# A change to a kernel

A Trainium2 kernel in Tile for eight cores. Each change is traced through the code before it is run; then its result is given, and at the end why.

## The reference

~~~python
import numpy as np
import jax
import jax.numpy as jnp
def _softmax(x, axis=-1):
    return jax.nn.softmax(x, axis=axis)
def _gelu(x):
    return jax.nn.gelu(x, approximate=True)
def _silu(x):
    return jax.nn.silu(x)
def _sigmoid(x):
    return jax.nn.sigmoid(x)
def _layernorm(x, axis=-1, eps=1e-05):
    m = jnp.mean(x, axis=axis, keepdims=True)
    v = jnp.var(x, axis=axis, keepdims=True)
    return (x - m) / jnp.sqrt(v + eps)
def _scatter_add(tgt, idx, src, axis=0):
    return tgt.at[idx].add(src)
def _segment_sum(src, seg, n):
    return jax.ops.segment_sum(src, seg, n)
kernel_name = 'mk_seq_preln_d1_jaxref_r8_7d34bc'
def setup_float32(seed: int=0):
    np.random.seed(seed)
    _w = jnp.asarray
    def _L0_attn_setup():
        import jax, jax.numpy as jnp
        import numpy as np
        key = jax.random.key(0)
        k1, k2, k3 = jax.random.split(key, 3)
        N, S, D = (8, 256, 128)
        x = jax.random.normal(k1, (N, S, D), dtype=jnp.float32)
        std = np.sqrt(2.0 / D).astype(np.float32)
        w_lhs = jax.random.normal(k2, (1, 1, D), dtype=jnp.float32) * std
        w_rhs = jax.random.normal(k3, (1, 1, D), dtype=jnp.float32) * std
        return {'x': x, 'w_lhs': w_lhs, 'w_rhs': w_rhs}
    _L0_attn_in = _L0_attn_setup()
    def _L0_ffn_setup():
        import math
        import jax, jax.numpy as jnp
        import numpy as np
        TOP_K = 2
        _GELU_C = math.sqrt(2.0 / math.pi)
        def gelu_new(x):
            return 0.5 * x * (1.0 + jnp.tanh(_GELU_C * (x + 0.044715 * x * x * x)))
        key = jax.random.key(0)
        ks = jax.random.split(key, 6)
        B, T, C, E, H = (2, 256, 128, 8, 512)
        s_in = 1.0 / math.sqrt(C)
        s_hid = 1.0 / math.sqrt(H)
        return {'x': jax.random.normal(ks[0], (B, T, C), dtype=jnp.float32), 'router_w': jax.random.normal(ks[1], (E, C), dtype=jnp.float32) * s_in, 'w_fc': jax.random.normal(ks[2], (E, C, H), dtype=jnp.float32) * s_in, 'b_fc': jax.random.normal(ks[3], (E, H), dtype=jnp.float32) * 0.02, 'w_proj': jax.random.normal(ks[4], (E, H, C), dtype=jnp.float32) * s_hid, 'b_proj': jax.random.normal(ks[5], (E, C), dtype=jnp.float32) * 0.02}
    _L0_ffn_in = _L0_ffn_setup()
    _d = {'L0_attn_x': _L0_attn_in['x'], 'L0_attn_w_lhs': _L0_attn_in['w_lhs'], 'L0_attn_w_rhs': _L0_attn_in['w_rhs'], 'L0_ffn_router_w': _L0_ffn_in['router_w'], 'L0_ffn_w_fc': _L0_ffn_in['w_fc'], 'L0_ffn_b_fc': _L0_ffn_in['b_fc'], 'L0_ffn_w_proj': _L0_ffn_in['w_proj'], 'L0_ffn_b_proj': _L0_ffn_in['b_proj']}
    _x0 = _d['L0_attn_x']
    _d['L0_attn_x'] = jax.random.normal(jax.random.fold_in(jax.random.key(0), 1), (4, 1024, 128), dtype=_x0.dtype)
    del _x0
    return _d
def reference_float32(L0_attn_x, L0_attn_w_lhs, L0_attn_w_rhs, L0_ffn_router_w, L0_ffn_w_fc, L0_ffn_b_fc, L0_ffn_w_proj, L0_ffn_b_proj):
    def _L0_attn_ref(x, w_lhs, w_rhs):
        import jax, jax.numpy as jnp
        import numpy as np
        lhs = x * w_lhs
        rhs = x * w_rhs
        scores = jnp.einsum('nsd,ntd->nst', lhs, rhs)
        attn = jax.nn.softmax(scores, axis=2)
        return jnp.einsum('nst,ntd->nsd', attn, x)
    def _L0_ffn_ref(x, router_w, w_fc, b_fc, w_proj, b_proj):
        import math
        import jax, jax.numpy as jnp
        import numpy as np
        TOP_K = 2
        _GELU_C = math.sqrt(2.0 / math.pi)
        def gelu_new(x):
            return 0.5 * x * (1.0 + jnp.tanh(_GELU_C * (x + 0.044715 * x * x * x)))
        B, T, C = x.shape
        E = router_w.shape[0]
        N = B * T
        xf = x.reshape(N, C)
        logits = xf @ router_w.T
        probs = jax.nn.softmax(logits, axis=-1)
        topk_probs, topk_idx = jax.lax.top_k(probs, TOP_K)
        topk_probs = topk_probs / jnp.sum(topk_probs, axis=-1, keepdims=True)
        combine = jnp.zeros((N, E), dtype=x.dtype).at[jnp.arange(N)[:, None], topk_idx].add(topk_probs)
        h = gelu_new(jnp.einsum('nc,ech->neh', xf, w_fc) + b_fc)
        out = jnp.einsum('neh,ehc->nec', h, w_proj) + b_proj
        y = jnp.einsum('nec,ne->nc', out, combine)
        return y.reshape(B, T, C)
    x = L0_attn_x
    x = x + _L0_attn_ref(_layernorm(x, axis=-1), L0_attn_w_lhs, L0_attn_w_rhs)
    x = x + _L0_ffn_ref(_layernorm(x, axis=-1), L0_ffn_router_w, L0_ffn_w_fc, L0_ffn_b_fc, L0_ffn_w_proj, L0_ffn_b_proj)
    return x
_drawn_inputs = setup_float32
def setup_float32(seed=0):
    import zlib
    import numpy as np
    out = dict(_drawn_inputs(seed))
    spreads = {}
    factors = {'L0_ffn_b_fc': 6.116, 'L0_ffn_b_proj': 4.093}
    for name, (base, spread) in spreads.items():
        noise = np.random.default_rng([zlib.crc32(name.encode()), seed]).standard_normal(out[name].shape)
        drawn = base * np.exp(spread * noise) if base else spread * noise
        out[name] = jnp.asarray(drawn.astype(out[name].dtype))
    for name, factor in factors.items():
        out[name] = (out[name] * factor).astype(out[name].dtype)
    return out
def setup_inputs():
    return {k: jnp.asarray(v).astype(jnp.bfloat16) for k, v in setup_float32(0).items()}
def reference(**inputs):
    out = reference_float32(**{k: v.astype(jnp.float32) for k, v in inputs.items()})
    return jax.tree.map(lambda v: v.astype(jnp.bfloat16), out)
~~~

## The kernel

This version passes the check below.

~~~python
from contextlib import ExitStack
import concourse.bass as bass
from concourse import mybir
from concourse.masks import make_identity
F32 = mybir.dt.float32
BF = mybir.dt.bfloat16
ACT = mybir.ActivationFunctionType
ALU = mybir.AluOpType
ET = mybir.EngineType
PSUM = bass.MemoryType.PSUM
AXX = mybir.AxisListType.X
def input_shard_spec():
    return {"L0_attn_x": (("core_a", "core_b"), None, None)}
def kernel(tc, ins, outs):
    nc = tc.nc
    x = ins["L0_attn_x"]
    wl, wr = ins["L0_attn_w_lhs"], ins["L0_attn_w_rhs"]
    rw = ins["L0_ffn_router_w"]
    wfc, bfc = ins["L0_ffn_w_fc"], ins["L0_ffn_b_fc"]
    wpj, bpj = ins["L0_ffn_w_proj"], ins["L0_ffn_b_proj"]
    out = outs[0]
    with tc.tile_pool(name="sb", bufs=1) as sb, tc.tile_pool(name="wk", bufs=3) as wk, \
         tc.tile_pool(name="psB", bufs=2, space=PSUM) as psB, \
         tc.tile_pool(name="psC", bufs=2, space=PSUM) as psC, \
         ExitStack() as ffn_pools, ExitStack() as attn_pools, \
         tc.manual_schedule(engines={ET.PE, ET.Activation, ET.DVE, ET.SP, ET.Pool}):
        S = lambda shape, dt, name: sb.tile(shape, dt, name=name)
        psA = attn_pools.enter_context(tc.tile_pool(name="psA", bufs=4, space=PSUM))
        warm = S([128, 512], BF, "warm")
        nc.vector.memset(warm[:], 0.0)
        pw0 = psA.tile([128, 512], F32, name="pw0", tag="a")
        def warmup(n, w=512):
            for _ in range(n):
                nc.tensor.matmul(pw0[:, 0:w], lhsT=warm[:, 0:128], rhs=warm[:, 0:w], start=True, stop=True)
        warmup(5)
        xs = S([128, 2, 256], BF, "xs")
        xs2 = [S([128, 2, 128], BF, f"xs2{j}") for j in range(2)]
        xv = x.rearrange("n (h t) d -> (n h) t d", h=2)
        nc.sync.dma_start(out=xs[:], in_=xv[:, 0:256, :].rearrange("h (p j) d -> p h (j d)", j=2))
        nc.sync.dma_start(out=xs2[0][:], in_=xv[:, 256:384, :].rearrange("h p d -> p h d"))
        nc.scalar.dma_start(out=xs2[1][:], in_=xv[:, 384:512, :].rearrange("h p d -> p h d"))
        wlr = S([128, 2], BF, "wlr")
        nc.scalar.dma_start(out=wlr[:, 0:1], in_=wl.rearrange("a b d -> d (a b)"))
        nc.scalar.dma_start(out=wlr[:, 1:2], in_=wr.rearrange("a b d -> d (a b)"))
        nc.scalar.preload_act_table_set("natural_log_exp_and_others")
        w1r = S([128, 8, 512], BF, "w1r")
        w1b = S([128, 8, 512], BF, "w1b")
        w1 = S([128, 8, 512], BF, "w1")
        w2 = S([128, 8, 4, 128], BF, "w2")
        bps = S([8, 128], BF, "bps")
        wfcv = wfc.rearrange("e c h -> c e h")
        for q in range(2):
            es = slice(4 * q, 4 * q + 4)
            nc.sync.dma_start(out=w1r[1:128, es, :], in_=wfcv[1:128, es, :])
            nc.sync.dma_start(out=w1b[1:128, es, :], in_=wfcv[0:1, es, :].broadcast_to([127, 4, 512]))
        nc.sync.dma_start(out=w2[:], in_=wpj.rearrange("e (p j) c -> p e j c", j=4))
        nc.sync.dma_start(out=bps[:], in_=bpj[:, :])
        rws = S([8, 128], BF, "rws")
        nc.gpsimd.dma_start(out=rws[:], in_=rw[:, :])
        wrow = S([1, 2, 128], BF, "wrow")
        nc.gpsimd.dma_start(out=w1b[0:1].rearrange("p e h -> p (e h)"), in_=warm[0:8, :])
        nc.gpsimd.dma_start(out=w1r[0:1], in_=bfc.rearrange("(a e) h -> a e h", a=1))
        nc.sync.dma_start(out=wrow[:, 0, :], in_=wl.rearrange("a b d -> a (b d)"))
        nc.sync.dma_start(out=wrow[:, 1, :], in_=wr.rearrange("a b d -> a (b d)"))
        own = nc.vector.snap(nc.vector.partition_id() % 2)
        wprod = S([1, 128], F32, "wprod")
        wmax = S([1, 1], F32, "wmax")
        flag = S([1, 1], mybir.dt.int32, "flag")
        guard_engines = [ET.PE, ET.Activation, ET.DVE, ET.Pool, ET.SP]
        guard_regs = nc.alloc_registers("guard", engines=guard_engines)
        def guard_flag():
            nc.vector.tensor_tensor(wprod[:], wrow[:, 0, :], wrow[:, 1, :], op=ALU.mult)
            nc.vector.tensor_reduce(wmax[:], wprod[:], axis=AXX, op=ALU.max, apply_absolute_value=True)
            nc.vector.tensor_scalar(flag[:], wmax[:], 128.0, 60.0, op0=ALU.mult, op1=ALU.is_gt)
        def guard_load(*engines):
            for e in engines:
                nc.engines[e].reg_load(guard_regs[e], flag[0:1, 0:1])
        ident = S([128, 128], BF, "ident")
        make_identity(nc, ident[:])
        center = S([128, 128], BF, "center")
        nc.gpsimd.tensor_scalar(center[:], ident[:], 1.0 / 128, None, op0=ALU.subtract)
        mhalf = S([128, 8], F32, "mhalf")
        nc.gpsimd.memset(mhalf[:], -0.5)
        iot = S([128, 8], F32, "iot")
        nc.gpsimd.iota(iot[:], pattern=[[1, 8]], base=0, channel_multiplier=0, allow_small_or_imprecise_dtypes=True)
        xn = S([128, 8, 146], BF, "xn")
        nc.gpsimd.memset(xn[:, :, 128:129], 1.0)
        eps = S([128, 1], F32, "eps")
        nc.gpsimd.memset(eps[:], 1e-5)
        xn2 = S([128, 4, 128], BF, "xn2")
        nc.gpsimd.memset(xn2[:, :, 0:1], 1.0)
        wcol = S([128, 1], F32, "wcol")
        nc.gpsimd.tensor_tensor(wcol[:], wlr[:, 0:1], wlr[:, 1:2], op=ALU.mult)
        st = S([128, 8, 6], F32, "st")
        mv = S([128, 8, 2], F32, "mv")
        rstd = S([128, 8], F32, "rstd")
        kT = S([128, 8, 128], BF, "kT")
        qT = S([128, 512], BF, "qT")
        def src(k):
            half = own if k < 4 else 1 - own
            j = k % 4
            if j > 1:
                return xs2[j - 2][:, bass.ds(half, 1), :].rearrange("p a d -> p (a d)")
            return xs[:, bass.ds(half, 1), 128 * j:128 * j + 128].rearrange("p a d -> p (a d)")
        def rstd_act(r, v):
            nc.scalar.activation(r, v, ACT.Ln, bias=eps[:, 0:1])
            nc.scalar.activation(r, r, ACT.Exp, scale=-0.5)
        def bn(lo, hi):
            for k in range(lo, hi):
                nc.vector.bn_stats(st[:, k, :], src(k))
        def aggr(lo, hi):
            for k in range(lo, hi):
                nc.vector.bn_aggr(mv[:, k, :], st[:, k, :])
        def norm(k):
            nc.vector.tensor_scalar(xn[:, k, 0:128], src(k), mv[:, k, 0:1], rstd[:, k:k + 1],
                                    op0=ALU.subtract, op1=ALU.mult)
        pxT = psA.tile([128, 8, 128], BF, name="pxT", tag="a")
        xT = S([128, 8, 128], BF, "xT")
        rwT = S([128, 8], BF, "rwT")
        rwf = S([128, 8], F32, "rwf")
        rwp = S([128, 2, 8], BF, "rwp")
        L0 = S([128, 4, 8], F32, "L0")
        def x_T(js):
            for h in range(2):
                for j in js:
                    nc.tensor.transpose(pxT[:, 4 * h + j, :], xs2[j - 2][:, h, :] if j > 1 else xs[:, h, 128 * j:128 * j + 128], ident[:])
        def router_rows(lhs, out):
            for q in range(2):
                nc.tensor.matmul(out, lhsT=lhs, rhs=rwp[:, q, :], start=(q == 0), stop=(q == 1))
        def xn_pair(lo, hi, p):
            nc.vector.tensor_copy(xn[:, lo:hi, 129:137], p)
        def xn_pair_lo(lo, hi, p):
            nc.vector.tensor_tensor(xn[:, lo:hi, 137:145], p, xn[:, lo:hi, 129:137], op=ALU.subtract)
        x_T((0, 1))
        prw = psB.tile([128, 8], BF, name="prw", tag="b")
        nc.tensor.transpose(prw[:], rws[:], ident[0:8, 0:8])
        warmup(1)
        x_T((2, 3))
        warmup(1)
        bn(0, 2)
        bn(4, 5)
        bn(3, 4)
        bn(2, 3)
        aggr(0, 4)
        rstd_act(rstd[:, 0:4], mv[:, 0:4, 1])
        nc.scalar.activation(xT[:], pxT[:], ACT.Copy)
        bn(5, 7)
        nc.vector.tensor_copy(rwT[:], prw[:])
        prc = psB.tile([128, 8], F32, name="prc", tag="b")
        nc.tensor.matmul(prc[:], lhsT=center[:], rhs=rwT[:], start=True, stop=True)
        warmup(1, 256)
        nc.scalar.activation(rwf[:], prc[:], ACT.Copy)
        nc.gpsimd.tensor_copy(rwp[:, 0, :], rwf[:])
        nc.gpsimd.tensor_tensor(rwp[:, 1, :], rwf[:], rwp[:, 0, :], op=ALU.subtract)
        pt0 = [psC.tile([128, 2, 128], BF, name=f"pt0{i}", tag="c") for i in range(2)]
        for k in range(4):
            norm(k)
            nc.tensor.transpose(pt0[k // 2][:, k % 2, :], xn[:, k, 0:128], ident[:])
            if k < 3:
                warmup(1, 128)
        warmup(2, 256)
        nc.vector.tensor_copy(kT[:, 0:2, :], pt0[0][:])
        aggr(4, 7)
        rstd_act(rstd[:, 4:7], mv[:, 4:7, 1])
        nc.vector.tensor_copy(kT[:, 2:4, :], pt0[1][:])
        pr0 = psC.tile([128, 12, 8], F32, name="pr0", tag="c")
        for k in range(4):
            router_rows(kT[:, k, :], pr0[:, k, :])
        bn(7, 8)
        nc.vector.tensor_scalar(qT[:], kT[:, 0:4, :].rearrange("p a b -> p (a b)"), wcol[:, 0:1], None, op0=ALU.mult)
        aggr(7, 8)
        rstd_act(rstd[:, 7:8], mv[:, 7:8, 1])
        ex = [S([128, 8, 256], BF, f"ex{h}") for h in range(2)]
        av01 = [psB.tile([128, 145], F32, name=f"av{h}", tag="b") for h in range(2)]
        av = {0: av01[0][:], 1: av01[1][:]}
        def scores(s, g):
            sc = psA.tile([128, 4, 128], F32, name="sc", tag="a")
            for i in range(4):
                nc.tensor.matmul(sc[:, i, :], lhsT=kT[:, 4 * g + i, :], rhs=qT[:, s * 128:(s + 1) * 128],
                                 start=True, stop=True)
            return sc
        def exps(s, g, sc):
            nc.scalar.activation(ex[s // 2][:, 4 * g:4 * g + 4, (s % 2) * 128:(s % 2) * 128 + 128], sc[:], ACT.Exp)
        def avmm(s, g):
            for t in range(4 * g, 4 * g + 4):
                nc.tensor.matmul(av[s], lhsT=ex[s // 2][:, t, (s % 2) * 128:(s % 2) * 128 + 128],
                                 rhs=xn[:, t, 0:145], start=(t == 0), stop=(t == 7))
        x1 = S([128, 4, 128], F32, "x1")
        rl = S([128, 4], F32, "rl")
        st2 = S([128, 4, 6], F32, "st2")
        mv2 = S([128, 4, 2], F32, "mv2")
        rs2 = S([128, 4], F32, "rs2")
        hT = S([128, 4, 128], BF, "hT")
        lg = S([128, 4, 8], F32, "lg")
        def recip(s):
            nc.vector.reciprocal(rl[:, s:s + 1], av[s][:, 128:129])
        def add1(s):
            nc.vector.scalar_tensor_tensor(x1[:, s, :], in0=av[s][:, 0:128], scalar=rl[:, s:s + 1],
                                           in1=src(s), op0=ALU.mult, op1=ALU.add)
        def lgA(s):
            nc.vector.scalar_tensor_tensor(lg[:, s, :], in0=av[s][:, 129:137], scalar=rl[:, s:s + 1],
                                           in1=L0[:, s, :], op0=ALU.mult, op1=ALU.add)
        def lgB(s):
            nc.vector.scalar_tensor_tensor(lg[:, s, :], in0=av[s][:, 137:145], scalar=rl[:, s:s + 1],
                                           in1=lg[:, s, :], op0=ALU.mult, op1=ALU.add)
        def bn2(s):
            nc.vector.bn_stats(st2[:, s, :], x1[:, s, :])
        def ag2(s):
            nc.vector.bn_aggr(mv2[:, s, :], st2[:, s, :])
        def rstd2(lo, hi):
            hs = slice(lo, hi)
            nc.gpsimd.tensor_scalar(rs2[:, hs], mv2[:, hs, 1], 1e-5, None, op0=ALU.add)
            nc.gpsimd.tensor_tensor(rs2[:, hs], rs2[:, hs], mhalf[:, hs], op=ALU.pow)
        def ln2(eng, lo, hi):
            for s in range(lo, hi):
                eng.tensor_scalar(xn2[:, s, 1:128], x1[:, s, 1:128], mv2[:, s, 0:1], rs2[:, s:s + 1],
                                        op0=ALU.subtract, op1=ALU.mult)
        def ln2T(lo, hi):
            pt = psB.tile([128, hi - lo, 128], BF, name="pt2", tag="b")
            for s in range(lo, hi):
                nc.tensor.transpose(pt[:, s - lo, :], xn2[:, s, :], ident[:])
            return pt
        def ln2Tc(lo, hi, pt):
            nc.vector.tensor_copy(hT[:, lo:hi, :], pt[:])
        top = S([128, 4, 8], F32, "top")
        tix = S([128, 4, 8], mybir.dt.uint32, "tix")
        tif = S([128, 4, 2], F32, "tif")
        dl = S([128, 4, 1], F32, "dl")
        th = S([128, 4, 1], F32, "th")
        w12 = S([128, 4, 2], F32, "w12")
        r1 = S([128, 4, 8], F32, "r1")
        r2 = S([128, 4, 8], F32, "r2")
        hsum = S([128, 4, 8], F32, "hsum")
        hdif = S([128, 4, 8], F32, "hdif")
        cmb = S([128, 4, 8], F32, "cmb")
        acc = S([128, 4, 128], F32, "acc")
        acc2 = S([128, 2, 128], F32, "acc2")
        xb = S([128, 4, 128], F32, "xb")
        cmbb = S([128, 4, 8], BF, "cmbb")
        cT = S([8, 4, 128], BF, "cT")
        def router_max(lo, hi):
            for s in range(lo, hi):
                nc.vector.max(top[:, s, :], lg[:, s, :])
        def router_idx(lo, hi):
            hs = slice(lo, hi)
            for s in range(lo, hi):
                nc.vector.max_index(tix[:, s, :], top[:, s, :], lg[:, s, :])
            nc.vector.tensor_tensor(dl[:, hs, 0], top[:, hs, 0], top[:, hs, 1], op=ALU.subtract)
        def router_if(lo, hi):
            nc.vector.tensor_copy(tif[:, lo:hi, :], tix[:, lo:hi, 0:2])
        def router_dl(lo, hi):
            nc.vector.tensor_tensor(dl[:, lo:hi, 0], dl[:, lo:hi, 0], rs2[:, lo:hi], op=ALU.mult)
        def router_th(lo, hi):
            nc.scalar.activation(th[:, lo:hi, :], dl[:, lo:hi, :], ACT.Tanh, scale=0.5)
        def router_m1(s):
            for q, r in ((0, r1), (1, r2)):
                nc.vector.tensor_scalar(r[:, s, :], iot[:], tif[:, s, q:q + 1], 0.5, op0=ALU.is_equal, op1=ALU.mult)
            nc.vector.tensor_tensor(hsum[:, s, :], r1[:, s, :], r2[:, s, :], op=ALU.add)
            nc.vector.tensor_tensor(hdif[:, s, :], r1[:, s, :], r2[:, s, :], op=ALU.subtract)
        def router_c1(s):
            nc.vector.scalar_tensor_tensor(cmb[:, s, :], in0=hdif[:, s, :], scalar=th[:, s, :], in1=hsum[:, s, :],
                                           op0=ALU.mult, op1=ALU.add)
        def router_m(lo, hi):
            hs = slice(lo, hi)
            n = hi - lo
            for q, r in ((0, r1), (1, r2)):
                nc.vector.tensor_tensor(r[:, hs, :], iot[:].rearrange("p (a e) -> p a e", a=1).broadcast_to([128, n, 8]),
                                        tif[:, hs, q:q + 1].broadcast_to([128, n, 8]), op=ALU.is_equal)
        def router_c(lo, hi, eng=nc.vector):
            hs = slice(lo, hi)
            n = hi - lo
            for q, sg in ((0, 0.5), (1, -0.5)):
                eng.tensor_scalar(w12[:, hs, q:q + 1], th[:, hs, :], sg, 0.5, op0=ALU.mult, op1=ALU.add)
            for q, r in ((0, r1), (1, r2)):
                eng.tensor_tensor(r[:, hs, :], r[:, hs, :], w12[:, hs, q:q + 1].broadcast_to([128, n, 8]), op=ALU.mult)
            eng.tensor_tensor(cmb[:, hs, :], r1[:, hs, :], r2[:, hs, :], op=ALU.add)
        def comb_T(lo, hi, eng=nc.vector):
            pct = psC.tile([8, hi - lo, 128], BF, name="pct", tag="c")
            for s in range(lo, hi):
                nc.tensor.transpose(pct[:, s - lo, :], cmbb[:, s, :], ident[:])
            eng.tensor_copy(cT[:, lo:hi, :], pct[:])
        def bias2(lo, hi, eng=nc.vector):
            pbp = psC.tile([128, hi - lo, 128], F32, name="pbp", tag="c")
            for s in range(lo, hi):
                nc.tensor.matmul(pbp[:, s - lo, :], lhsT=cT[:, s, :], rhs=bps[:], start=True, stop=True)
            for s in (2, 0):
                eng.tensor_tensor(xb[:, s:s + 2, :], pbp[:, s:s + 2, :], x1[:, s:s + 2, :], op=ALU.add)
        def fold(eng, lo, hi):
            for e in range(lo, hi):
                eng.tensor_tensor(w1[:, e, :], w1r[:, e, :], w1b[:, e, :], op=ALU.subtract)
        fold(nc.gpsimd, 2, 4)
        sc0 = [scores(k, 0) for k in range(4)]
        for k in range(4):
            exps(k, 0, sc0[k])
        for k in range(4, 8):
            norm(k)
        xn_pair(0, 4, pr0[:, 0:4, :])
        pt1 = psC.tile([128, 4, 128], BF, name="pt1", tag="c")
        for k in range(4, 8):
            nc.tensor.transpose(pt1[:, k - 4, :], xn[:, k, 0:128], ident[:])
        xn_pair_lo(0, 4, pr0[:, 0:4, :])
        for k in range(8):
            router_rows(xT[:, k, :], pr0[:, 4 + k, :])
        nc.vector.tensor_copy(kT[:, 4:8, :], pt1[:])
        fold(nc.vector, 0, 1)
        nc.vector.tensor_copy(L0[:].rearrange("p (a k) e -> p a k e", a=1),
                              pr0[:, 4:12, :].rearrange("p (h k) e -> p h k e", h=2)[:, bass.ds(own, 1)])
        sc1 = [scores(0, 1)]
        pr1 = psC.tile([128, 4, 8], F32, name="pr1", tag="c")
        for k in range(4):
            router_rows(kT[:, 4 + k, :], pr1[:, k, :])
        sc1.append(scores(1, 1))
        avmm(0, 0)
        fold(nc.vector, 1, 2)
        xn_pair(4, 8, pr1[:])
        xn_pair_lo(4, 8, pr1[:])
        exps(0, 1, sc1[0])
        sc1.append(scores(2, 1))
        exps(1, 1, sc1[1])
        avmm(0, 1)
        exps(2, 1, sc1[2])
        sc1.append(scores(3, 1))
        exps(3, 1, sc1[3])
        fold(nc.gpsimd, 4, 6)
        fold(nc.gpsimd, 6, 7)
        avmm(1, 0)
        avmm(1, 1)
        av23 = psC.tile([128, 2, 145], F32, name="av23", tag="c")
        for s in (2, 3):
            av[s] = av23[:, s - 2, :]
        y0 = S([128, 128], F32, "y0")
        epl = S([128, 1], F32, "epl")
        nc.vector.scalar_tensor_tensor(y0[:], in0=src(0), scalar=av[0][:, 128:129], in1=av[0][:, 0:128],
                                       op0=ALU.mult, op1=ALU.add)
        nc.vector.tensor_scalar(epl[:], av[0][:, 128:129], av[0][:, 128:129], 1e-5, op0=ALU.mult, op1=ALU.mult)
        nc.vector.bn_stats(st2[:, 0, :], y0[:])
        nc.vector.scalar_tensor_tensor(lg[:, 0, :], in0=L0[:, 0, :], scalar=av[0][:, 128:129],
                                       in1=av[0][:, 129:137], op0=ALU.mult, op1=ALU.add)
        ag2(0)
        recip(0)
        nc.scalar.activation(rs2[:, 0:1], mv2[:, 0:1, 1], ACT.Ln, bias=epl[:, 0:1])
        nc.scalar.activation(rs2[:, 0:1], rs2[:, 0:1], ACT.Exp, scale=-0.5)
        nc.scalar.preload_act_table(ACT.Gelu_apprx_tanh)
        nc.vector.tensor_tensor(lg[:, 0, :], lg[:, 0, :], av[0][:, 137:145], op=ALU.add)
        recip(1)
        add1(1)
        router_max(0, 1)
        avmm(2, 0)
        avmm(2, 1)
        avmm(3, 0)
        avmm(3, 1)
        nc.vector.tensor_scalar(xn2[:, 0, 1:128], y0[:, 1:128], mv2[:, 0, 0:1], rs2[:, 0:1], op0=ALU.subtract, op1=ALU.mult)
        pt0_ = ln2T(0, 1)
        bn2(1)
        ln2Tc(0, 1, pt0_)
        ag2(1)
        fold(nc.vector, 7, 8)
        lgA(1)
        router_idx(0, 1)
        rstd2(1, 2)
        ln2(nc.gpsimd, 1, 2)
        nc.gpsimd.tensor_scalar(x1[:, 0, :], y0[:], rl[:, 0:1], None, op0=ALU.mult)
        lgB(1)
        router_dl(0, 1)
        router_if(0, 1)
        nc.vector.reciprocal(rl[:, 2:4], av23[:, :, 128])
        router_m1(0)
        add1(2)
        add1(3)
        hb = {}
        p2s = []
        attn_pools.close()
        psP = ffn_pools.enter_context(tc.tile_pool(name="psP", bufs=4, space=PSUM, reuse_waits="tile"))
        def ffn1(s, e):
            p1 = psP.tile([128, 4, 128], F32, name="p1", tag="p")
            hh = wk.tile([128, 4, 128], BF, name="hh", bufs=6)
            hb[s, e] = hh
            for j in range(4):
                nc.tensor.matmul(p1[:, j, :], lhsT=w1[:, e, j:512:4], rhs=hT[:, s, :], start=True, stop=True)
            nc.scalar.activation(hh[:], p1[:], ACT.Gelu_apprx_tanh)
        def ffn2(s, e, dst, pool):
            hh = hb.pop((s, e))
            if s < 2 and e % 2:
                p2 = p2s.pop()
            else:
                p2 = pool.tile([128, 2, 128], F32, name="p2", tag="b" if pool is psB else "c")
            for j in range(4):
                nc.tensor.matmul(p2[:, e % 2, :], lhsT=hh[:, j, :], rhs=w2[:, e, j, :], start=(j == 0), stop=(j == 3))
            if s < 2 and e % 2 == 0:
                p2s.append(p2)
                return
            for k in ((e - 1, e) if s < 2 else (e,)):
                a = (acc2 if s < 2 and k % 2 else acc)[:, s, :]
                if s < 2 and k < 2:
                    nc.vector.tensor_scalar(a, p2[:, k % 2, :], cmb[:, s, k:k + 1], None, op0=ALU.mult)
                else:
                    nc.vector.scalar_tensor_tensor(dst if k == 7 and s > 1 else a, in0=p2[:, k % 2, :], scalar=cmb[:, s, k:k + 1],
                                                   in1=xb[:, s, :] if k == 0 else a, op0=ALU.mult, op1=ALU.add)
        def finish(s, dst, eng=nc.vector):
            eng.tensor_tensor(acc[:, s, :], acc[:, s, :], xb[:, s, :], op=ALU.add)
            eng.tensor_tensor(dst, acc[:, s, :], acc2[:, s, :], op=ALU.add)
        ov = out.rearrange("n (h t) d -> (n h) t d", h=2)
        ov01 = ov[:, 0:256, :].rearrange("r (p j) d -> p r (j d)", j=2)
        mine = [S([128, n * 128], BF, f"mine{c}") for c, n in enumerate((2, 1, 1))]
        every = [S([128, 8, 256], BF, "every0"), S([64, 8, 2, 128], BF, "every1"), S([64, 8, 2, 128], BF, "every2")]
        final = [mine[0][:, 0:128], mine[0][:, 128:256], mine[1][:], mine[2][:]]
        with tc.collective(replica_groups=[list(range(8))], shared_outs=[e[:] for e in every], sems=3) as cc:
            def exchange(c):
                if c == 0:
                    cc.remote_dma_broadcast_einops(every[c][:], mine[c][:], remote_sem=cc.sems[c], repeat="R p f -> S p R f")
                else:
                    cc.remote_dma_broadcast_einops(every[c][:], mine[c][:], remote_sem=cc.sems[c],
                                                   repeat="R (q t) f -> S q R t f", sizes={"t": 2})
            last = S([128, 1], BF, "last")
            def store(c, eng=nc.sync):
                cc.wait_inc(cc.sems[c], 16, acquire=[every[c][:]])
                if c == 0:
                    nc.sync.dma_start(out=ov01, in_=every[c][:])
                else:
                    j = 128 * c + 128
                    eng.dma_start(out=ov[:, j:j + 128, :].rearrange("r (q t) d -> q r (t d)", t=2),
                                      in_=every[c].rearrange("q r t d -> q r (t d)"))
            steps = [(s, e) for s in range(4) for e in range(8)]
            issued = 0
            def ahead(n):
                nonlocal issued
                while issued < min(n, len(steps)):
                    ffn1(*steps[issued])
                    issued += 1
            ahead(1)
            router_th(0, 1)
            router_c1(0)
            ahead(4)
            nc.vector.tensor_tensor(lg[:, 2:4, :], av23[:, :, 129:137], rl[:, 2:4].rearrange("p (s a) -> p s a", a=1).broadcast_to([128, 2, 8]), op=ALU.mult)
            bn2(2)
            nc.vector.tensor_tensor(r1[:, 2:4, :], av23[:, :, 137:145], rl[:, 2:4].rearrange("p (s a) -> p s a", a=1).broadcast_to([128, 2, 8]), op=ALU.mult)
            for i, (s, e) in enumerate(steps):
                ahead(i + (4 if i < 14 else 3))
                ffn2(s, e, final[s], psC if (i // 2 if s < 2 else i) % 2 else psB)
                if i == 0:
                    nc.vector.tensor_tensor(lg[:, 2:4, :], lg[:, 2:4, :], L0[:, 2:4, :], op=ALU.add)
                    bn2(3)
                    ag2(2)
                    nc.vector.tensor_tensor(lg[:, 2:4, :], lg[:, 2:4, :], r1[:, 2:4, :], op=ALU.add)
                    ag2(3)
                    rstd2(2, 4)
                if i == 1:
                    router_max(1, 4)
                if i == 2:
                    pt1_ = ln2T(1, 2)
                    ln2Tc(1, 2, pt1_)
                    router_idx(1, 4)
                if i == 3:
                    router_if(1, 4)
                    router_dl(1, 4)
                    ln2(nc.gpsimd, 2, 3)
                if i == 4:
                    router_m(1, 4)
                    router_th(1, 4)
                    router_c(1, 4, nc.gpsimd)
                    nc.gpsimd.tensor_copy(cmbb[:], cmb[:])
                    ln2(nc.gpsimd, 3, 4)
                if i == 13:
                    comb_T(0, 4)
                if i == 9:
                    pt2_ = ln2T(2, 4)
                    ln2Tc(2, 4, pt2_)
                if i == 15:
                    bias2(0, 4)
                if i == 16:
                    for k in range(2):
                        finish(k, final[k], nc.gpsimd)
                    exchange(0)
                    store(0)
                if i == 20:
                    guard_flag()
                if i == 23:
                    exchange(1)
                    guard_load(ET.Pool, ET.SP)
                if i == 31:
                    exchange(2)
                    nc.scalar.activation(last[:], final[3][:, 0:1], ACT.Copy)
                    store(1, nc.scalar)
                    store(2)
        guard_load(ET.PE, ET.Activation, ET.DVE)
        def stable():
            nc.scalar.preload_act_table_set("natural_log_exp_and_others")
            mx = S([128, 4], F32, "mx")
            er = S([128, 1024], BF, "er")
            for s in range(4):
                rows = [psP.tile([128, 512], F32, name="row", tag="p") for _ in range(2)]
                for g in range(2):
                    nc.tensor.matmul(rows[g][:], lhsT=qT[:, s * 128:(s + 1) * 128],
                                     rhs=kT[:, 4 * g:4 * g + 4, :].rearrange("p a b -> p (a b)"), start=True, stop=True)
                    nc.vector.tensor_reduce(mx[:, g:g + 1], rows[g][:], axis=AXX, op=ALU.max)
                nc.vector.tensor_tensor(mx[:, 2:3], mx[:, 0:1], mx[:, 1:2], op=ALU.max)
                nc.vector.tensor_scalar(mx[:, 3:4], mx[:, 2:3], -1.0, None, op0=ALU.mult)
                for g in range(2):
                    nc.scalar.activation(er[:, 512 * g:512 * g + 512], rows[g][:], ACT.Exp, bias=mx[:, 3:4])
                for g in range(2):
                    pe_ = psC.tile([128, 4, 128], BF, name="pe_", tag="c")
                    for i in range(4):
                        t = 4 * g + i
                        nc.tensor.transpose(pe_[:, i, :], er[:, t * 128:(t + 1) * 128], ident[:])
                    nc.vector.tensor_copy(ex[s // 2][:, 4 * g:4 * g + 4, (s % 2) * 128:(s % 2) * 128 + 128], pe_[:])
                avs = psB.tile([128, 145], F32, name="avs", tag="b")
                av[s] = avs[:]
                avmm(s, 0)
                avmm(s, 1)
                recip(s)
                add1(s)
                lgA(s)
                bn2(s)
                lgB(s)
                ag2(s)
            rstd_act(rs2[:], mv2[:, :, 1])
            nc.scalar.preload_act_table(ACT.Gelu_apprx_tanh)
            ln2(nc.vector, 0, 4)
            ln2Tc(0, 4, ln2T(0, 4))
            router_max(0, 4)
            router_idx(0, 4)
            router_if(0, 4)
            router_dl(0, 4)
            router_m(0, 4)
            router_th(0, 4)
            router_c(0, 4)
            nc.vector.tensor_copy(cmbb[:], cmb[:])
            comb_T(0, 4)
            bias2(0, 4)
            mine_s = S([128, 4, 128], BF, "mine_s")
            every_s = S([128, 8, 512], BF, "every_s")
            with tc.collective(replica_groups=[list(range(8))], shared_outs=[every_s[:]], sems=1) as cs:
                for s in range(4):
                    for e in range(8):
                        ffn1(s, e)
                        ffn2(s, e, mine_s[:, s, :], psB)
                    if s < 2:
                        finish(s, mine_s[:, s, :])
                cs.remote_dma_broadcast_einops(every_s[:], mine_s.rearrange("p a b -> p (a b)"),
                                               remote_sem=cs.sems[0], repeat="R p f -> S p R f")
                cs.wait_inc(cs.sems[0], 16, acquire=[every_s[:]])
                nc.sync.dma_start(out=ov01, in_=every_s[:, :, 0:256])
                for j in (256, 384):
                    nc.sync.dma_start(out=ov[:, j:j + 128, :].rearrange("r p d -> p r d"), in_=every_s[:, :, j:j + 128])
        unsafe = bass.RuntimeValue.of_register_unchecked(guard_regs, min_val=0, max_val=1)
        with tc.If(unsafe != 0, preferred_fallthrough_block=False):
            stable()
~~~

## The check

Each version is built for the chip and then run in the instruction-level simulator with its race detector on. The run must end, and the outputs must be finite and agree with the reference within bounds. A version can fail by a data race, a semaphore race, a deadlock, NaN or inf, wrong values, a read of memory that it has not written, or a refusal by the build. The simulator fills memory that was never written with NaN and refuses most reads of bytes that still belong to an earlier tile. Tile gives a tile its slot at its first write; tiles of one tag take their slots in the order in which the code first writes them, while other ready work may be reordered; a deadlock over slots is found when the kernel is built. The race detector takes semaphore waits and drains, with what follows from them, as order. Queue order serves between TensorE's matmuls and transposes, except in the row-tile case below; on another engine it does not order a compute instruction's write after an earlier compute instruction's read, whatever the distance. It also counts as data races, when nothing orders them, two engines on one PSUM bank and 32-partition quadrant, reads included; two matmuls from different row tiles of one tiling mode into one bank and quadrant; and two Pool instructions in which different Q7 cores both read or both write the same 16 partitions, the cores being counted from each operand's start partition. A wait on an engine's compute instruction covers its earlier compute instructions. Most reads of SBUF or PSUM bytes last written under another tensor's name are refused, padding included.

## Change 1, to the kernel above

~~~diff
--- before.py
+++ after.py
@@ -47,14 +47,16 @@
         w1b = S([128, 8, 512], BF, "w1b")
         w1 = S([128, 8, 512], BF, "w1")
         w2 = S([128, 8, 4, 128], BF, "w2")
-        bps = S([8, 128], BF, "bps")
+        bps = S([128, 4, 128], BF, "bps")
+        nc.vector.memset(bps[:], 0.0)
         wfcv = wfc.rearrange("e c h -> c e h")
         for q in range(2):
             es = slice(4 * q, 4 * q + 4)
             nc.sync.dma_start(out=w1r[1:128, es, :], in_=wfcv[1:128, es, :])
             nc.sync.dma_start(out=w1b[1:128, es, :], in_=wfcv[0:1, es, :].broadcast_to([127, 4, 512]))
         nc.sync.dma_start(out=w2[:], in_=wpj.rearrange("e (p j) c -> p e j c", j=4))
-        nc.sync.dma_start(out=bps[:], in_=bpj[:, :])
+        for s in range(4):
+            nc.sync.dma_start(out=bps[8 * s:8 * s + 8, s, :], in_=bpj[:, :])
         rws = S([8, 128], BF, "rws")
         nc.gpsimd.dma_start(out=rws[:], in_=rw[:, :])
         wrow = S([1, 2, 128], BF, "wrow")
@@ -89,6 +91,8 @@
         nc.gpsimd.memset(eps[:], 1e-5)
         xn2 = S([128, 4, 128], BF, "xn2")
         nc.gpsimd.memset(xn2[:, :, 0:1], 1.0)
+        cmbb = S([128, 128], BF, "cmbb")
+        nc.gpsimd.memset(cmbb[:], 0.0)
         wcol = S([128, 1], F32, "wcol")
         nc.gpsimd.tensor_tensor(wcol[:], wlr[:, 0:1], wlr[:, 1:2], op=ALU.mult)
         st = S([128, 8, 6], F32, "st")
@@ -236,8 +240,7 @@
         acc = S([128, 4, 128], F32, "acc")
         acc2 = S([128, 2, 128], F32, "acc2")
         xb = S([128, 4, 128], F32, "xb")
-        cmbb = S([128, 4, 8], BF, "cmbb")
-        cT = S([8, 4, 128], BF, "cT")
+        cT = S([128, 128], BF, "cT")
         def router_max(lo, hi):
             for s in range(lo, hi):
                 nc.vector.max(top[:, s, :], lg[:, s, :])
@@ -274,17 +277,16 @@
             for q, r in ((0, r1), (1, r2)):
                 eng.tensor_tensor(r[:, hs, :], r[:, hs, :], w12[:, hs, q:q + 1].broadcast_to([128, n, 8]), op=ALU.mult)
             eng.tensor_tensor(cmb[:, hs, :], r1[:, hs, :], r2[:, hs, :], op=ALU.add)
-        def comb_T(lo, hi, eng=nc.vector):
-            pct = psC.tile([8, hi - lo, 128], BF, name="pct", tag="c")
-            for s in range(lo, hi):
-                nc.tensor.transpose(pct[:, s - lo, :], cmbb[:, s, :], ident[:])
-            eng.tensor_copy(cT[:, lo:hi, :], pct[:])
-        def bias2(lo, hi, eng=nc.vector):
-            pbp = psC.tile([128, hi - lo, 128], F32, name="pbp", tag="c")
-            for s in range(lo, hi):
-                nc.tensor.matmul(pbp[:, s - lo, :], lhsT=cT[:, s, :], rhs=bps[:], start=True, stop=True)
+        def comb_T():
+            pct = psC.tile([128, 128], BF, name="pct", tag="c")
+            nc.tensor.transpose(pct[:], cmbb[:], ident[:])
+            nc.vector.tensor_copy(cT[:], pct[:])
+        def bias2():
+            pbp = psC.tile([128, 4, 128], F32, name="pbp", tag="c")
+            nc.tensor.matmul(pbp[:].rearrange("p s c -> p (s c)"), lhsT=cT[:], rhs=bps[:].rearrange("p s c -> p (s c)"),
+                             start=True, stop=True)
             for s in (2, 0):
-                eng.tensor_tensor(xb[:, s:s + 2, :], pbp[:, s:s + 2, :], x1[:, s:s + 2, :], op=ALU.add)
+                nc.vector.tensor_tensor(xb[:, s:s + 2, :], pbp[:, s:s + 2, :], x1[:, s:s + 2, :], op=ALU.add)
         def fold(eng, lo, hi):
             for e in range(lo, hi):
                 eng.tensor_tensor(w1[:, e, :], w1r[:, e, :], w1b[:, e, :], op=ALU.subtract)
@@ -359,7 +361,6 @@
         router_idx(0, 1)
         rstd2(1, 2)
         ln2(nc.gpsimd, 1, 2)
-        nc.gpsimd.tensor_scalar(x1[:, 0, :], y0[:], rl[:, 0:1], None, op0=ALU.mult)
         lgB(1)
         router_dl(0, 1)
         router_if(0, 1)
@@ -412,14 +413,16 @@
                     cc.remote_dma_broadcast_einops(every[c][:], mine[c][:], remote_sem=cc.sems[c],
                                                    repeat="R (q t) f -> S q R t f", sizes={"t": 2})
             last = S([128, 1], BF, "last")
-            def store(c, eng=nc.sync):
+            def store(c, eng=()):
                 cc.wait_inc(cc.sems[c], 16, acquire=[every[c][:]])
                 if c == 0:
                     nc.sync.dma_start(out=ov01, in_=every[c][:])
                 else:
                     j = 128 * c + 128
-                    eng.dma_start(out=ov[:, j:j + 128, :].rearrange("r (q t) d -> q r (t d)", t=2),
-                                      in_=every[c].rearrange("q r t d -> q r (t d)"))
+                    o = ov[:, j:j + 128, :].rearrange("r (q t) d -> q r (t d)", t=2)
+                    v = every[c].rearrange("q r t d -> q r (t d)")
+                    for e, r in zip(eng, (slice(0, 4), slice(4, 8))):
+                        e.dma_start(out=o[:, r, :], in_=v[:, r, :])
             steps = [(s, e) for s in range(4) for e in range(8)]
             issued = 0
             def ahead(n):
@@ -458,15 +461,16 @@
                     router_m(1, 4)
                     router_th(1, 4)
                     router_c(1, 4, nc.gpsimd)
-                    nc.gpsimd.tensor_copy(cmbb[:], cmb[:])
+                    nc.gpsimd.tensor_copy(cmbb[:, 0:32], cmb[:].rearrange("p s e -> p (s e)"))
                     ln2(nc.gpsimd, 3, 4)
+                    nc.gpsimd.tensor_scalar(x1[:, 0, :], y0[:], rl[:, 0:1], None, op0=ALU.mult)
                 if i == 13:
-                    comb_T(0, 4)
-                if i == 9:
+                    comb_T()
+                if i == 11:
                     pt2_ = ln2T(2, 4)
                     ln2Tc(2, 4, pt2_)
                 if i == 15:
-                    bias2(0, 4)
+                    bias2()
                 if i == 16:
                     for k in range(2):
                         finish(k, final[k], nc.gpsimd)
@@ -480,8 +484,8 @@
                 if i == 31:
                     exchange(2)
                     nc.scalar.activation(last[:], final[3][:, 0:1], ACT.Copy)
-                    store(1, nc.scalar)
-                    store(2)
+                    store(1, (nc.scalar, nc.scalar))
+                    store(2, (nc.sync, nc.scalar))
         guard_load(ET.PE, ET.Activation, ET.DVE)
         def stable():
             nc.scalar.preload_act_table_set("natural_log_exp_and_others")
@@ -524,9 +528,9 @@
             router_m(0, 4)
             router_th(0, 4)
             router_c(0, 4)
-            nc.vector.tensor_copy(cmbb[:], cmb[:])
-            comb_T(0, 4)
-            bias2(0, 4)
+            nc.vector.tensor_copy(cmbb[:, 0:32], cmb[:].rearrange("p s e -> p (s e)"))
+            comb_T()
+            bias2()
             mine_s = S([128, 4, 128], BF, "mine_s")
             every_s = S([128, 8, 512], BF, "every_s")
             with tc.collective(replica_groups=[list(range(8))], shared_outs=[every_s[:]], sems=1) as cs:
~~~

### Trace

1. The diff, hunk by hunk.
 - `bps` goes from `[8, 128]` to `[128, 4, 128]` BF. A DVE memset is added, and four SP DMAs into `bps[8 * s:8 * s + 8, s, :]` replace one.
 - `cmbb` becomes `[128, 128]`, declared earlier, with a Pool memset.
 - `cT` becomes `[128, 128]`.
 - `comb_T` uses one transpose into `pct` `[128, 128]` BF. `bias2` uses one matmul into `pbp` `[128, 4, 128]` F32. Both stay on psC tag "c".
 - The Pool write of `x1[:, 0, :]` leaves the attention tail.
 - `store` takes a tuple of engines and splits `r` into 0:4 and 4:8.
 - At i == 4, the copy goes to `cmbb[:, 0:32]` and the `x1[:, 0, :]` write arrives. `ln2T(2, 4)` moves from i == 9 to i == 11.
 - The i == 31 stores use (scalar, scalar) and (sync, scalar).
 - `stable()` uses the new helpers.

2. `bps` bytes. Does anything read `bps` rows that were never written? `nc.vector.memset(bps[:], 0.0)` covers all 128 partitions × 512 elements. The DMAs then cover rows 0–7 of block 0, 8–15 of block 1, and so on to 24–31 of block 3. They are mutually disjoint. Each overlaps the memset, so the tracked write-after-write puts a semaphore between DVE and SP. A plain DMA copy may start at any partition, and each source is `bpj[:, :]` = [8, 128], matching the destination. Every byte is written under the name `bps`.

3. `cmbb` bytes. The Pool memset writes 128 × 128. At i == 4, Pool copies `cmb[:].rearrange("p s e -> p (s e)")` (4 × 8 = 32 columns) into `cmbb[:, 0:32]`. Both Pool writes start at partition 0, so the same Q7 core serves the same 16 partitions in each. The Trainium skill's GPSIMD page warns only where a different core touched the partitions in the previous instruction; the overlap is also a tracked dependency. Inputs: `cmb[:, 0, :]` comes from DVE `router_c1(0)`, which stands before the loop, and `cmb[:, 1:4, :]` from Pool `router_c(1, 4, nc.gpsimd)` just above. Columns 32–127 stay zero.

4. Is the merged arithmetic right? The transpose gives `pct[k, t] = cmbb[t, k]`, so row k = 8s + e holds cmb[t, s, e].
 - k = 0 is (s 0, e 0), k = 13 is (1, 5), k = 31 is (3, 7), and rows 32–127 are zero.
 - The matmul computes sum over k of cT[k, t] · bps[k, (s c)]. For s = 1 only rows 8–15 have nonzero `bps`, giving sum over e of cmb[t, 1, e] · b_proj[e, c].
 - That is the old per-s product. The added terms are 0 × 0 or a finite combine weight × 0, so no NaN enters.

5. Legality of the new PE operands. The transpose output is BF like its input, 256 bytes per partition in unit steps with an even run. The matmul's moving operand is 128 × 512 BF, and its output is 512 fp32 = 2048 bytes, exactly one bank. The PSUM page's limit is one bank, so it fits. `start=True, stop=True` stands on a single matmul, so no second group shares the zero region. `pct` is copied by DVE to SBUF `cT`, with a tracked wait before and after. DVE then reads one PSUM input, `pbp`, with `x1` from SBUF.

6. Slots of psC and psB around the move. For s < 2, `(i // 2) % 2` picks the pool on even i: i = 8 → psB, i = 10 → psC, i = 12 → psB, i = 14 → psC.
 - The psB order was p2(8), pt2, p2(12). With pt2 at i == 11 it is still p2(8), pt2, p2(12).
 - psC: p2(10), pct at 13, p2(14), pbp at 15, unchanged.
 - Each p2 pair is finished at the odd step before the later tile is written: p2(10) ends at 11, p2(14) at 15. Two slots per tag suffice, and no new cycle arises.

7. Is `hT[:, 2:4, :]` written too late? Step 16 is the first with s = 2. At i = 11, `ahead(15)` issues indices up to 14; i = 12 issues 15; i = 13 calls `ahead(17)`, issuing index 16. The copy `ln2Tc(2, 4, pt2_)` at i == 11 precedes it. `xn2` rows 2 and 3 come from Pool at i = 3 and 4. The move is safe by two trips.

8. Moved `x1[:, 0, :]`. Who reads it between the old and new positions? `ln2(nc.gpsimd, 1, 2)` and the later calls use s = 1, 2, 3; token block 0 is normalised from `y0`. `bn2(1..3)` do not touch it. The first reader is `bias2()` at i == 15, which reads `x1[:, 0:2, :]`, after the write at i == 4. The inputs `y0` and `rl[:, 0:1]` are not overwritten before then: the later reciprocals touch column 1 and columns 2:4. `x1` keeps its single slot. In `stable()`, `add1(0)` rewrites it later, with a tracked order. Closed.

9. Stores. `o` is [64, 8, 256] and `v` is [64, 8, 256]; the slices 0:4 and 4:8 cover all eight `r` without overlap. `store(0)` takes `eng=()` and only its `ov01` branch. For c = 1, both halves issue from ACT; for c = 2, from SP and ACT. Could the ACT half of `every[2]` read before the arrival? `cc.wait_inc(cc.sems[c], 16, acquire=[every[c][:]])` is written first and names the whole tile, so each DMA on either queue depends on that acquire. The engine that runs `wait_inc` is not printed; `cc` tracks it and each DMA follows the acquired tile. The count 16 and the semaphores are unchanged, so no increment is added. On the liveness side, `exchange(2)` precedes both stores on every core, so ACT waiting for `every[1]` blocks no exchange.

10. `stable()`: DVE writes `cmbb[:, 0:32]` from `cmb`, and columns 32:128 are still the zero fill; `cT` and `xb` are rewritten under the same names. SBUF grows per partition by 768 for `bps` and 192 for `cmbb`, and falls by 768 for `cT`: 192 bytes net, so no sum is needed.

11. Weighing. No read of unwritten bytes, no bank conflict and no slot inversion was found. The riskiest new access is the ACT read of `every[2]`, closed by the `acquire=[every[c][:]]` line; next is the 128-row product, closed by the two memsets. The forecast is that this version passes.

Verdict before the run: it passes the check (chance of passing: 90 in 100).

### Result

The version passed the check.

## Why change 1 passed

A near version gave wrong values:

~~~text
AssertionError: relative error 5.654371e-02 > 2e-2
assert 0.05654370587917334 < 0.02
~~~

From that version to this one:

~~~diff
--- before.py
+++ after.py
@@ -49,4 +49,5 @@
         w2 = S([128, 8, 4, 128], BF, "w2")
         bps = S([128, 4, 128], BF, "bps")
+        nc.vector.memset(bps[:], 0.0)
         wfcv = wfc.rearrange("e c h -> c e h")
         for q in range(2):
@@ -91,5 +92,4 @@
         xn2 = S([128, 4, 128], BF, "xn2")
         nc.gpsimd.memset(xn2[:, :, 0:1], 1.0)
-        nc.gpsimd.memset(bps[:], 0.0)
         cmbb = S([128, 128], BF, "cmbb")
         nc.gpsimd.memset(cmbb[:], 0.0)
~~~

The change could most easily have broken at the fill of `bps`. The merged `bias2` multiplies all 128 rows of `cT` by all of `bps`, so the result is right only if rows 8s to 8s+7 of block s hold `bpj` and the other rows below 32 of that block are zero; rows 32 to 127 meet the zero rows of `cT` and need only be finite. That needs the zero fill to come before the four DMAs `nc.sync.dma_start(out=bps[8 * s:8 * s + 8, s, :], in_=bpj[:, :])`.

In the passing version `nc.vector.memset(bps[:], 0.0)` is written directly after the declaration, ahead of those DMAs. Tile derives its waits from the order in which the code writes the accesses, so each DMA waits for the memset.

The near version differs only in this line: `nc.gpsimd.memset(bps[:], 0.0)` stood after the four DMAs. Tile then ordered the fill after the loads, correctly synchronised, and it erased the biases. `bias2` added zero, the `b_proj` term was lost, and the run ended with finite values and the message "relative error 5.654371e-02 > 2e-2". No race is reported there because the overwrite was ordered. The rule comes from the language's tracking of write-after-write in code order; the message shows the size of the loss.

On a chip. No chip run of this version is shown, and a pass in the simulator leaves that open.

The trace in hindsight. Step 2 decided it: it put the memset before the DMAs and named the tracked write-after-write. Step 4 then gave the block product that depends on those zeros.

Step 9 left one point open, "The engine that runs `wait_inc` is not printed". By default `wait_inc` executes nothing and holds no engine; later accesses of `every[c]` wait for the count, so both halves of each store wait. Its sentence "ACT waiting for `every[1]` blocks no exchange" stands, since `exchange(2)` is written before both stores.

Recounted: `bps` 1024 − 256 = 768, `cmbb` 256 − 64 = 192, `cT` 1024 − 256 = 768, net 192 bytes. Slot parities and the `ahead` counts hold. No conclusion of the trace is false; only step 9's premise that some engine runs `wait_inc` is, since by default none does.

To carry over. When a small operand is widened and padded with zeros so that several matmuls become one, check that the zero fill is written in the code before the loads that it surrounds; a later fill is ordered too, and silently erases them.
